# A change to a kernel

A Trainium2 kernel in Tile for eight cores. Each change is traced through the code before it is run; then its result is given, and at the end why.

## The inputs

From the reference program:

~~~python
kernel_name = 'mk_cond_resid_d4_seqx_r2_b9a6c9'
~~~

The reference program's inputs, by name, type and shape, before any split over the cores:

~~~text
x: bfloat16 [128, 128, 2048]
cond_128: bfloat16 [128, 128]
fside_S_0: bfloat16 [128]
L0_cond_weight: bfloat16 [128, 32, 9]
L0_cond_c_weight: bfloat16 [128, 128]
L1_cond_W0: bfloat16 [128, 128]
L1_cond_b0: bfloat16 [128]
L1_cond_W1: bfloat16 [128, 128]
L1_cond_b1: bfloat16 [128]
L1_cond_W2: bfloat16 [128, 8]
L1_cond_b2: bfloat16 [8]
L1_cond_weight: bfloat16 [8, 128, 128, 1]
L1_cond_bias_k: bfloat16 [8, 128]
L2_cond_W0: bfloat16 [128, 128]
L2_cond_b0: bfloat16 [128]
L2_cond_W1: bfloat16 [128, 128]
L2_cond_b1: bfloat16 [128]
L2_cond_W2: bfloat16 [128, 8]
L2_cond_b2: bfloat16 [8]
L2_cond_weight: bfloat16 [8, 128, 128, 1]
L2_cond_bias_k: bfloat16 [8, 128]
L3_cond_weight: bfloat16 [128, 32, 9]
L3_cond_c_weight: bfloat16 [128, 128]
~~~

## The kernel

This version passes the check below.

~~~python
import ml_dtypes
import numpy as np
from concourse import bass, mybir
from concourse.libnrt import ArmIdentity, get_dma_mask_from_physical
NB = 18
NSLOT = 2
NARMS = 128
L = 2048
BF = mybir.dt.bfloat16
F32 = mybir.dt.float32
ACTF = mybir.ActivationFunctionType
ALU = mybir.AluOpType
ET = mybir.EngineType
def input_shard_spec():
    return {}
def _routes():
    arms = [ArmIdentity(k, n=NARMS) for k in range(NARMS)]
    phys = {a.logical: a for a in arms}
    return arms, phys
def kernel(tc, ins, outs):
    nc = tc.nc
    out = outs[0]
    x = ins["x"]
    ident_np = np.eye(128, dtype=np.float32).astype(ml_dtypes.bfloat16)
    ident_dram = nc.inline_tensor(ident_np, name="ident_const")
    from contextlib import ExitStack
    es = ExitStack()
    with es:
        pool = es.enter_context(tc.tile_pool(name="keep", bufs=1))
        work = es.enter_context(tc.tile_pool(name="work", bufs=2))
        pbig = es.enter_context(tc.tile_pool(name="pbig", bufs=6, space=bass.MemoryType.PSUM))
        psml = es.enter_context(tc.tile_pool(name="psml", bufs=2, space=bass.MemoryType.PSUM))
        pid = nc.partition_id()
        rbuf = pool.tile([128, NSLOT, 7, L], BF, name="rbuf")
        o_t = [pool.tile([128, L], BF, name=f"o{i}") for i in range(NB)]
        T_t = [pool.tile([128, 4, L + 8], BF, name=f"T{i}") for i in range(2)]
        P_t = [pool.tile([128, 4, 514], BF, name=f"P{i}") for i in range(2)]
        def bsel(r):
            return pid * 2 + r if r < 2 else pid * 16 + (r - 2)
        def load_x(r):
            T = T_t[r % 2]
            src = x[bass.ds(bsel(r), 1), :, :].rearrange("o (g c) l -> c (o g) l", g=4)
            for k in range(4):
                nc.sync.dma_start(out=T[k * 32 : (k + 1) * 32, :, 4 - k : 4 - k + L], in_=src)
        ident = pool.tile([128, 128], BF, name="ident")
        nc.scalar.dma_start(out=ident[:], in_=ident_dram[:])
        cond = pool.tile([NB, 128], BF, name="cond")
        nc.sync.dma_start(out=cond[0:2, :], in_=ins["cond_128"][bass.ds(pid * 2, 2), :])
        nc.sync.dma_start(out=cond[2:NB, :], in_=ins["cond_128"][bass.ds(pid * 16, 16), :])
        W0, W1, W2, b0, b1, b2r, wk, bk = {}, {}, {}, {}, {}, {}, {}, {}
        for i, ln in ((0, "L1"), (1, "L2")):
            W0[i] = pool.tile([128, 128], BF, name=f"W0_{i}")
            nc.scalar.dma_start(out=W0[i][:], in_=ins[f"{ln}_cond_W0"][:, :])
            W1[i] = pool.tile([128, 128], BF, name=f"W1_{i}")
            nc.scalar.dma_start(out=W1[i][:], in_=ins[f"{ln}_cond_W1"][:, :])
            W2[i] = pool.tile([128, 8], BF, name=f"W2_{i}")
            nc.scalar.dma_start(out=W2[i][:], in_=ins[f"{ln}_cond_W2"][:, :])
            b2r[i] = pool.tile([1, 8], BF, name=f"b2r_{i}")
            nc.scalar.dma_start(out=b2r[i][:], in_=ins[f"{ln}_cond_b2"][:].unsqueeze(0))
            bk[i] = pool.tile([8, 128], BF, name=f"bk_{i}")
            nc.scalar.dma_start(out=bk[i][:], in_=ins[f"{ln}_cond_bias_k"][:, :])
        colb = pool.tile([128, 8], BF, name="colb")
        colf = pool.tile([128, 8], F32, name="colf")
        for j, nm in enumerate(["L1_cond_b0", "L2_cond_b0", "L1_cond_b1", "L2_cond_b1", "fside_S_0"]):
            nc.gpsimd.dma_start(out=colb[:, j : j + 1], in_=ins[nm][:].unsqueeze(1))
        nc.vector.tensor_copy(colf[:, 0:5], colb[:, 0:5])
        load_x(0)
        wn = {}
        cw = {}
        for i, ln in ((0, "L0"), (1, "L3")):
            wn[i] = pool.tile([128, 32, 9], BF, name=f"wn_{i}")
            nc.sync.dma_start(out=wn[i][:], in_=ins[f"{ln}_cond_weight"][:, :, :])
            cw[i] = pool.tile([128, 128], BF, name=f"cw_{i}")
            nc.sync.dma_start(out=cw[i][:], in_=ins[f"{ln}_cond_c_weight"][:, :])
        for i, ln in ((0, "L1"), (1, "L2")):
            wk[i] = pool.tile([128, 8, 128], BF, name=f"wk_{i}")
            nc.sync.dma_start(
                out=wk[i][:], in_=ins[f"{ln}_cond_weight"][:, :, :, :].rearrange("k o i u -> o k (i u)")
            )
        for T in T_t:
            nc.gpsimd.memset(T[:, :, 0:4], 0.0)
            nc.gpsimd.memset(T[:, :, L : L + 8], 0.0)
        for P in P_t:
            nc.gpsimd.memset(P[:, :, 0:1], 0.0)
            nc.gpsimd.memset(P[:, :, 513:514], 0.0)
        def ps_small(shape, dt, name):
            return psml.tile(shape, dt, name=name, tag="psml")
        S = pool.tile([128, 4, 32], BF, name="S")
        for g in range(4):
            q = slice(32 * g, 32 * g + 32)
            nc.vector.tensor_copy(S[q, :, :], ident[q, q].unsqueeze(1).broadcast_to([32, 4, 32]))
        G = pool.tile([128, 4], F32, name="G")
        nc.vector.memset(G[:], 0.0)
        for g in range(4):
            nc.vector.memset(G[32 * g : 32 * g + 32, g : g + 1], 1.0)
        ones = pool.tile([NB, 128], F32, name="ones")
        nc.vector.memset(ones[:], 1.0)
        onesb = pool.tile([1, NB], BF, name="onesb")
        nc.vector.memset(onesb[:], 1.0)
        pt = ps_small([128, NB], BF, "pt")
        nc.tensor.transpose(pt[:], cond[:], ident[0:NB, 0:NB])
        condT = pool.tile([128, NB], BF, name="condT")
        nc.vector.tensor_copy(condT[:], pt[:])
        ph = ps_small([128, 2, NB], F32, "ph")
        for i in (0, 1):
            nc.tensor.matmul(ph[:, i, :], lhsT=W0[i][:], rhs=condT[:], start=True, stop=True)
        h1 = pool.tile([128, 2, NB], BF, name="h1")
        for i in (0, 1):
            nc.scalar.activation(h1[:, i, :], ph[:, i, :], ACTF.Gelu, bias=colf[:, i : i + 1])
        ph2 = ps_small([128, 2, NB], F32, "ph2")
        for i in (0, 1):
            nc.tensor.matmul(ph2[:, i, :], lhsT=W1[i][:], rhs=h1[:, i, :], start=True, stop=True)
        h2 = pool.tile([128, 2, NB], BF, name="h2")
        for i in (0, 1):
            nc.scalar.activation(h2[:, i, :], ph2[:, i, :], ACTF.Gelu, bias=colf[:, 2 + i : 3 + i])
        pl = ps_small([NB, 2, 8], F32, "pl")
        for i in (0, 1):
            nc.tensor.matmul(pl[:, i, :], lhsT=h2[:, i, :], rhs=W2[i][:], start=True, stop=False)
            nc.tensor.matmul(pl[:, i, :], lhsT=onesb[:], rhs=b2r[i][:], start=False, stop=True)
        nmax = pool.tile([NB, 2], F32, name="nmax")
        nc.vector.tensor_reduce(nmax[:], pl[:], axis=mybir.AxisListType.X, op=ALU.max, negate=True)
        ex = pool.tile([NB, 2, 8], F32, name="ex")
        sm = pool.tile([NB, 2], F32, name="sm")
        for i in (0, 1):
            nc.scalar.activation(
                ex[:, i, :], pl[:, i, :], ACTF.Exp, bias=nmax[:, i : i + 1], accum_out=sm[:, i : i + 1]
            )
        rs = pool.tile([NB, 2], F32, name="rs")
        nc.vector.reciprocal(rs[:], sm[:])
        att = pool.tile([NB, 2, 8], F32, name="att")
        attb = pool.tile([NB, 2, 8], BF, name="attb")
        for i in (0, 1):
            nc.vector.tensor_scalar(att[:, i, :], ex[:, i, :], rs[:, i : i + 1], None, op0=ALU.mult)
        nc.vector.tensor_copy(attb[:], att[:])
        D = pool.tile([NB, 2, NB, 8], F32, name="D")
        for i in (0, 1):
            nc.vector.tensor_tensor(
                D[:, i, :, :],
                att[:, i, :].unsqueeze(1).broadcast_to([NB, NB, 8]),
                ident[0:NB, 0:NB].unsqueeze(2).broadcast_to([NB, NB, 8]),
                op=ALU.mult,
            )
        pa = ps_small([128, 2 * NB * 8], F32, "pa")
        nc.tensor.matmul(pa[:], lhsT=ones[:], rhs=D[:].rearrange("p a b c -> p (a b c)"), start=True, stop=True)
        abc = pool.tile([128, 2, NB, 8], F32, name="abc")
        nc.vector.tensor_copy(abc[:].rearrange("p a b c -> p (a b c)"), pa[:])
        pT = ps_small([8, 2, NB], BF, "pT")
        for i in (0, 1):
            nc.tensor.transpose(pT[:, i, :], attb[:, i, :], ident[0:NB, 0:NB])
        attT = pool.tile([8, 2, NB], BF, name="attT")
        nc.vector.tensor_copy(attT[:], pT[:])
        pb = ps_small([128, 2, NB], F32, "pb")
        for i in (0, 1):
            nc.tensor.matmul(pb[:, i, :], lhsT=bk[i][:], rhs=attT[:, i, :], start=True, stop=True)
        b1v = pool.tile([128, NB], BF, name="b1v")
        nc.vector.tensor_copy(b1v[:], pb[:, 0, :])
        b2v = pool.tile([128, NB], F32, name="b2v")
        nc.vector.tensor_copy(b2v[:], pb[:, 1, :])
        Wt = [pool.tile([128, 3, 128], BF, name="Wt0"), pool.tile([128, 12, 128], BF, name="Wt3")]
        for i, t0s in ((0, [0, 4, 8]), (1, list(range(-3, 9)))):
            wp = pool.tile([128, 16, 32], BF, name=f"wp_{i}")
            nc.gpsimd.memset(wp[:, 0:3, :], 0.0)
            nc.gpsimd.memset(wp[:, 12:16, :], 0.0)
            nc.gpsimd.tensor_copy(wp[:, 3:12, :], wn[i][:].rearrange("p c t -> p t c"))
            for a in range(0, len(t0s), 4):
                n = min(4, len(t0s) - a)
                pw = ps_small([128, n, 128], BF, "pw")
                for b in range(n):
                    t0 = t0s[a + b] + 3
                    nc.tensor.transpose(
                        pw[:, b, :], wp[:, t0 : t0 + 4, :].rearrange("p t c -> p (t c)"), ident[:]
                    )
                nc.vector.tensor_copy(Wt[i][:, a : a + n, :], pw[:])
        I4 = S[0:32, :, :].rearrange("p a b -> p (a b)")
        nc.vector.tensor_tensor(Wt[0][0:32, 1, :], Wt[0][0:32, 1, :], I4, op=ALU.add)
        for jp in range(4):
            q = slice(32 * jp, 32 * jp + 32)
            v = Wt[1][q, 4 - jp + 3, :]
            nc.vector.tensor_tensor(v, v, S[q, :, :].rearrange("p a b -> p (a b)"), op=ALU.add)
        pc = ps_small([128, 2, 128], BF, "pc")
        for i in (0, 1):
            nc.tensor.transpose(pc[:, i, :], cw[i][:], ident[:])
        cwT = pool.tile([128, 2, 128], BF, name="cwT")
        nc.vector.tensor_copy(cwT[:], pc[:])
        pbb = ps_small([128, 2, NB], F32, "pbb")
        for i in (0, 1):
            nc.tensor.matmul(pbb[:, i, :], lhsT=cwT[:, i, :], rhs=condT[:], start=True, stop=True)
        bias = pool.tile([128, 2, NB], F32, name="bias")
        nc.vector.tensor_scalar(bias[:], pbb[:], colf[:, 4:5], None, op0=ALU.add)
        w2T = pool.tile([128, 8, 128], BF, name="w2T")
        for a in (0, 4):
            pw = ps_small([128, 4, 128], BF, "pw2")
            for b in range(4):
                nc.tensor.transpose(pw[:, b, :], wk[1][:, a + b, :], ident[:])
            nc.vector.tensor_copy(w2T[:, a : a + 4, :], pw[:])
        def mm4(o, lhsT, rhs):
            for g in range(4):
                q = slice(32 * g, 32 * g + 32)
                nc.tensor.matmul(o[q], lhsT=lhsT[:, q], rhs=rhs, start=True, stop=True)
        def mix_mats(r):
            mats = []
            for i, w in ((0, wk[0]), (1, w2T)):
                acc = work.tile([128, 128], F32, name=f"acc{i}")
                m = work.tile([128, 128], BF, name=f"m{i}")
                for k in range(8):
                    nc.vector.scalar_tensor_tensor(
                        m[:] if k == 7 else acc[:],
                        w[:, k, :],
                        abc[:, i, r, k : k + 1],
                        ident[:] if k == 0 else acc[:],
                        op0=ALU.mult,
                        op1=ALU.add,
                    )
                mats.append(m)
            pm = ps_small([128, 128 + 8], F32, "pm")
            mm4(pm[:, 0:128], mats[0], mats[1][:])
            mm4(pm[:, 128:129], mats[1], b1v[:, r : r + 1])
            MT = work.tile([128, 128], BF, name="MT")
            nc.scalar.copy(MT[:], pm[:, 0:128])
            t = work.tile([128, 1], F32, name="t")
            nc.vector.tensor_tensor(t[:], pm[:, 128:129], b2v[:, r : r + 1], op=ALU.add)
            r4 = work.tile([128, 4], BF, name="r4")
            nc.vector.tensor_scalar(r4[:], G[:], t[:], None, op0=ALU.mult)
            p4 = ps_small([128, 4], F32, "p4")
            mm4(p4[:], S[:].rearrange("p a b -> p (a b)"), r4[:])
            bm = work.tile([128, 4], F32, name="bm")
            nc.vector.tensor_copy(bm[:], p4[:])
            return MT, bm
        def evac(eng, o, i, b):
            if eng == "A":
                nc.scalar.activation(o, i, ACTF.Identity, bias=b)
            else:
                nc.vector.tensor_scalar(o, i, b, None, op0=ALU.add)
        def pbig_tile(name):
            return pbig.tile([128, 512], F32, name=name, tag="pbig")
        def conv0(r):
            T = T_t[r % 2]
            y = work.tile([128, 4, 512], BF, name="y")
            for c in range(4):
                ps = pbig_tile("ps0")
                for q in range(3):
                    for g in range(4):
                        nc.tensor.matmul(
                            ps[32 * g : 32 * g + 32, :],
                            lhsT=Wt[0][:, q, 32 * g : 32 * g + 32],
                            rhs=T[:, g, c * 512 + 4 * q : c * 512 + 4 * q + 512],
                            start=q == 0,
                            stop=q == 2,
                        )
                evac(
                    "AADA"[c],
                    y[:, :, c * 128 : (c + 1) * 128].rearrange("p j m -> p m j"),
                    ps[:].rearrange("p (m j) -> p m j", j=4),
                    bias[:, 0, r : r + 1],
                )
            return y
        def mix(r, y, MT, bm):
            P = P_t[r % 2]
            for g in range(4):
                ps = pbig_tile("ps1")
                for j in range(4):
                    nc.tensor.matmul(
                        ps[32 * j : 32 * j + 32, :],
                        lhsT=MT[:, 32 * g : 32 * g + 32],
                        rhs=y[:, j, :],
                        start=True,
                        stop=True,
                    )
                evac("ADAA"[g], P[:, g, 1:513], ps[:], bm[:, g : g + 1])
        def conv3(r):
            P = P_t[r % 2]
            ov = o_t[r][:].rearrange("p (m j) -> p m j", j=4)
            for jp in range(4):
                ps = pbig_tile("ps3")
                for s in range(3):
                    t0 = 4 * (s - 1) - jp + 4 + 3
                    for g in range(4):
                        nc.tensor.matmul(
                            ps[32 * g : 32 * g + 32, :],
                            lhsT=Wt[1][:, t0, 32 * g : 32 * g + 32],
                            rhs=P[:, g, s : s + 512],
                            start=s == 0,
                            stop=s == 2,
                        )
                evac("ADAA"[jp], ov[:, :, jp], ps[:], bias[:, 1, r : r + 1])
        def batches(lo, hi):
            for r in range(lo, hi):
                if r + 1 < hi:
                    load_x(r + 1)
                MT, bm = mix_mats(r)
                y = conv0(r)
                if r > lo:
                    conv3(r - 1)
                mix(r, y, MT, bm)
            conv3(hi - 1)
        arms, phys = _routes()
        with tc.collective(replica_groups=[list(range(8))], shared_outs=[rbuf[:]], sems=2 * NSLOT) as cc:
            recv, credit = cc.sems[:NSLOT], cc.sems[NSLOT:]
            batches(0, 2)
            with tc.If(pid > 0):
                load_x(2)
                batches(2, NB)
            for arm in tc.SwitchCoreId(engines=[ET.Pool, ET.SP], n=NARMS):
                rank = arm.logical % 8
                base = arm.logical - rank
                root = phys[base]
                if rank != 0:
                    mask = get_dma_mask_from_physical(int(arm), int(root))
                    for r in range(NB):
                        s = r % NSLOT
                        if r >= NSLOT:
                            cc.wait_inc(credit[s], 1, block_collective=True)
                        cc.remote_dma(
                            rbuf[:, s, rank - 1, :],
                            o_t[r][:],
                            remote_sem=recv[s],
                            pid=root.pa.pnc,
                            routing_id=root.pa.rid,
                            dma_engine_mask=mask,
                        )
                else:
                    peers = [phys[base + p] for p in range(1, 8)]
                    tot = sum(bin(get_dma_mask_from_physical(int(q), int(arm))).count("1") for q in peers)
                    for r in range(2):
                        nc.sync.dma_start(out=out[r, :, :], in_=o_t[r][:])
                    for r in range(NB):
                        s = r % NSLOT
                        cc.wait_inc(recv[s], tot, acquire=[rbuf[:, s, :, :]])
                        for p in range(1, 8):
                            b = 2 * p + r if r < 2 else 16 * p + r - 2
                            nc.sync.dma_start(out=out[b, :, :], in_=rbuf[:, s, p - 1, :])
                        if r + NSLOT < NB:
                            for q in peers:
                                m = get_dma_mask_from_physical(int(arm), int(q))
                                cc.remote_sem_update(
                                    credit[s],
                                    pid=q.pa.pnc,
                                    routing_id=q.pa.rid,
                                    dma_engine_mask=m & -m,
                                    release=[rbuf[:, s, :, :]],
                                )
~~~

## The check

Each version is built for the chip and then run in the instruction-level simulator with its race detector on. The run must end, and the outputs must be finite and agree with the reference within bounds. A version can fail by a data race, a semaphore race, a deadlock, NaN or inf, wrong values, a read of memory that it has not written, or a refusal by the build. The simulator fills memory that was never written with NaN and refuses most reads of bytes that still belong to an earlier tile. Tile gives a tile its slot at its first write; tiles of one tag take their slots in the order in which the code first writes them, while other ready work may be reordered; a deadlock over slots is found when the kernel is built. The race detector takes semaphore waits and drains, with what follows from them, as order. Queue order serves between TensorE's matmuls and transposes, except in the row-tile case below; on another engine it does not order a compute instruction's write after an earlier compute instruction's read, whatever the distance. It also counts as data races, when nothing orders them, two engines on one PSUM bank and 32-partition quadrant, reads included; two matmuls from different row tiles of one tiling mode into one bank and quadrant; and two Pool instructions in which different Q7 cores both read or both write the same 16 partitions, the cores being counted from each operand's start partition. A wait on an engine's compute instruction covers its earlier compute instructions. Most reads of SBUF or PSUM bytes last written under another tensor's name are refused, padding included.

## Change 1, to the kernel above

~~~diff
--- before.py
+++ after.py
@@ -1,90 +1,95 @@
-import ml_dtypes
-import numpy as np
+from contextlib import ExitStack
 from concourse import bass, mybir
 from concourse.libnrt import ArmIdentity, get_dma_mask_from_physical
+from concourse.masks import make_identity
 NB = 18
-NSLOT = 2
+NSLOT = 4
+NRING = 9
 NARMS = 128
 L = 2048
+H = L // 4
 BF = mybir.dt.bfloat16
 F32 = mybir.dt.float32
 ACTF = mybir.ActivationFunctionType
 ALU = mybir.AluOpType
+AX = mybir.AxisListType
 ET = mybir.EngineType
 def input_shard_spec():
     return {}
 def _routes():
     arms = [ArmIdentity(k, n=NARMS) for k in range(NARMS)]
-    phys = {a.logical: a for a in arms}
-    return arms, phys
+    return {a.logical: a for a in arms}
 def kernel(tc, ins, outs):
     nc = tc.nc
     out = outs[0]
     x = ins["x"]
-    ident_np = np.eye(128, dtype=np.float32).astype(ml_dtypes.bfloat16)
-    ident_dram = nc.inline_tensor(ident_np, name="ident_const")
-    from contextlib import ExitStack
-    es = ExitStack()
-    with es:
+    with ExitStack() as es:
         pool = es.enter_context(tc.tile_pool(name="keep", bufs=1))
         work = es.enter_context(tc.tile_pool(name="work", bufs=2))
+        xpool = es.enter_context(tc.tile_pool(name="xp", bufs=2))
         pbig = es.enter_context(tc.tile_pool(name="pbig", bufs=6, space=bass.MemoryType.PSUM))
         psml = es.enter_context(tc.tile_pool(name="psml", bufs=2, space=bass.MemoryType.PSUM))
-        pid = nc.partition_id()
-        rbuf = pool.tile([128, NSLOT, 7, L], BF, name="rbuf")
-        o_t = [pool.tile([128, L], BF, name=f"o{i}") for i in range(NB)]
-        T_t = [pool.tile([128, 4, L + 8], BF, name=f"T{i}") for i in range(2)]
-        P_t = [pool.tile([128, 4, 514], BF, name=f"P{i}") for i in range(2)]
-        def bsel(r):
-            return pid * 2 + r if r < 2 else pid * 16 + (r - 2)
-        def load_x(r):
-            T = T_t[r % 2]
-            src = x[bass.ds(bsel(r), 1), :, :].rearrange("o (g c) l -> c (o g) l", g=4)
-            for k in range(4):
-                nc.sync.dma_start(out=T[k * 32 : (k + 1) * 32, :, 4 - k : 4 - k + L], in_=src)
-        ident = pool.tile([128, 128], BF, name="ident")
-        nc.scalar.dma_start(out=ident[:], in_=ident_dram[:])
-        cond = pool.tile([NB, 128], BF, name="cond")
-        nc.sync.dma_start(out=cond[0:2, :], in_=ins["cond_128"][bass.ds(pid * 2, 2), :])
-        nc.sync.dma_start(out=cond[2:NB, :], in_=ins["cond_128"][bass.ds(pid * 16, 16), :])
-        W0, W1, W2, b0, b1, b2r, wk, bk = {}, {}, {}, {}, {}, {}, {}, {}
+        def ps_small(shape, dt, name):
+            return psml.tile(shape, dt, name=name, tag="psml")
+        pid_sp = nc.sync.partition_id()
+        cond = pool.tile([128, 128], BF, name="cond")
+        nc.scalar.dma_start(out=cond[:], in_=ins["cond_128"][:, :])
+        W0, W1 = {}, {}
         for i, ln in ((0, "L1"), (1, "L2")):
             W0[i] = pool.tile([128, 128], BF, name=f"W0_{i}")
             nc.scalar.dma_start(out=W0[i][:], in_=ins[f"{ln}_cond_W0"][:, :])
+        for i, ln in ((0, "L1"), (1, "L2")):
             W1[i] = pool.tile([128, 128], BF, name=f"W1_{i}")
             nc.scalar.dma_start(out=W1[i][:], in_=ins[f"{ln}_cond_W1"][:, :])
-            W2[i] = pool.tile([128, 8], BF, name=f"W2_{i}")
-            nc.scalar.dma_start(out=W2[i][:], in_=ins[f"{ln}_cond_W2"][:, :])
-            b2r[i] = pool.tile([1, 8], BF, name=f"b2r_{i}")
-            nc.scalar.dma_start(out=b2r[i][:], in_=ins[f"{ln}_cond_b2"][:].unsqueeze(0))
-            bk[i] = pool.tile([8, 128], BF, name=f"bk_{i}")
-            nc.scalar.dma_start(out=bk[i][:], in_=ins[f"{ln}_cond_bias_k"][:, :])
-        colb = pool.tile([128, 8], BF, name="colb")
-        colf = pool.tile([128, 8], F32, name="colf")
-        for j, nm in enumerate(["L1_cond_b0", "L2_cond_b0", "L1_cond_b1", "L2_cond_b1", "fside_S_0"]):
-            nc.gpsimd.dma_start(out=colb[:, j : j + 1], in_=ins[nm][:].unsqueeze(1))
-        nc.vector.tensor_copy(colf[:, 0:5], colb[:, 0:5])
-        load_x(0)
-        wn = {}
-        cw = {}
+        xn = {}
+        def load_x(r, p):
+            b = p * 2 + r if r < 2 else p * 16 + (r - 2)
+            xn[r] = xpool.tile([128, L], BF, name="xn")
+            nc.sync.dma_start(out=xn[r][:], in_=x[bass.ds(b, 1), :, :].rearrange("o c l -> (o c) l"))
+        load_x(0, pid_sp)
+        wn, cw, wk = {}, {}, {}
         for i, ln in ((0, "L0"), (1, "L3")):
             wn[i] = pool.tile([128, 32, 9], BF, name=f"wn_{i}")
-            nc.sync.dma_start(out=wn[i][:], in_=ins[f"{ln}_cond_weight"][:, :, :])
             cw[i] = pool.tile([128, 128], BF, name=f"cw_{i}")
-            nc.sync.dma_start(out=cw[i][:], in_=ins[f"{ln}_cond_c_weight"][:, :])
+        for i in (0, 1):
+            wk[i] = pool.tile([128, 8, 129], BF, name=f"wk_{i}")
+        wsrc = [ins[f"{ln}_cond_weight"][:, :, :, :].rearrange("k o i u -> o k (i u)") for ln in ("L1", "L2")]
+        nc.sync.dma_start(out=wn[0][:], in_=ins["L0_cond_weight"][:, :, :])
+        nc.sync.dma_start(out=wk[0][:, :, 0:128], in_=wsrc[0])
+        nc.sync.dma_start(out=cw[0][:], in_=ins["L0_cond_c_weight"][:, :])
+        nc.sync.dma_start(out=wk[1][:, :, 0:128], in_=wsrc[1])
+        load_x(1, pid_sp)
+        nc.sync.dma_start(out=wn[1][:], in_=ins["L3_cond_weight"][:, :, :])
+        nc.sync.dma_start(out=cw[1][:], in_=ins["L3_cond_c_weight"][:, :])
+        ident = pool.tile([128, 129], BF, name="ident")
+        nc.gpsimd.memset(ident[:, 128:129], 0.0)
+        make_identity(nc, ident[:, 0:128])
+        ident_sq = ident[:, 0:128]
+        brow = pool.tile([1, 5, 128], BF, name="brow")
+        for j, nm in enumerate(["L1_cond_b0", "L2_cond_b0", "L1_cond_b1", "L2_cond_b1"]):
+            nc.gpsimd.dma_start(out=brow[:, j, :], in_=ins[nm][:].unsqueeze(0))
+        W2 = pool.tile([128, 2, 8], BF, name="W2")
+        b2row = pool.tile([1, 2, 8], BF, name="b2row")
+        bk = pool.tile([8, 2, 128], BF, name="bk")
         for i, ln in ((0, "L1"), (1, "L2")):
-            wk[i] = pool.tile([128, 8, 128], BF, name=f"wk_{i}")
-            nc.sync.dma_start(
-                out=wk[i][:], in_=ins[f"{ln}_cond_weight"][:, :, :, :].rearrange("k o i u -> o k (i u)")
-            )
-        for T in T_t:
-            nc.gpsimd.memset(T[:, :, 0:4], 0.0)
-            nc.gpsimd.memset(T[:, :, L : L + 8], 0.0)
-        for P in P_t:
+            nc.gpsimd.dma_start(out=W2[:, i, :], in_=ins[f"{ln}_cond_W2"][:, :])
+        for i, ln in ((0, "L1"), (1, "L2")):
+            nc.gpsimd.dma_start(out=b2row[:, i, :], in_=ins[f"{ln}_cond_b2"][:].unsqueeze(0))
+        nc.gpsimd.dma_start(out=brow[:, 4, :], in_=ins["fside_S_0"][:].unsqueeze(0))
+        for i, ln in ((0, "L1"), (1, "L2")):
+            nc.gpsimd.dma_start(out=bk[:, i, :], in_=ins[f"{ln}_cond_bias_k"][:, :])
+        onesb = pool.tile([1, 128], BF, name="onesb")
+        nc.vector.memset(onesb[:], 1.0)
+        warm = pool.tile([1, 8], F32, name="warm")
+        nc.scalar.activation(warm[:], onesb[:, 0:8], ACTF.Gelu)
+        pid = nc.partition_id()
+        rbuf = pool.tile([128, NSLOT, 7, L], BF, name="rbuf")
+        o_ring = [pool.tile([128, L], BF, name=f"o{i}") for i in range(NRING)]
+        X_t = [pool.tile([128, 4, 514], BF, name=f"X{i}") for i in range(2)]
+        P_t = [pool.tile([128, 4, 514], BF, name=f"P{i}") for i in range(2)]
+        for P in X_t + P_t:
             nc.gpsimd.memset(P[:, :, 0:1], 0.0)
             nc.gpsimd.memset(P[:, :, 513:514], 0.0)
-        def ps_small(shape, dt, name):
-            return psml.tile(shape, dt, name=name, tag="psml")
         S = pool.tile([128, 4, 32], BF, name="S")
         for g in range(4):
             q = slice(32 * g, 32 * g + 32)
@@ -93,171 +98,217 @@
         nc.vector.memset(G[:], 0.0)
         for g in range(4):
             nc.vector.memset(G[32 * g : 32 * g + 32, g : g + 1], 1.0)
-        ones = pool.tile([NB, 128], F32, name="ones")
-        nc.vector.memset(ones[:], 1.0)
-        onesb = pool.tile([1, NB], BF, name="onesb")
-        nc.vector.memset(onesb[:], 1.0)
-        pt = ps_small([128, NB], BF, "pt")
-        nc.tensor.transpose(pt[:], cond[:], ident[0:NB, 0:NB])
+        pt = ps_small([128, 128], BF, "pt")
+        nc.tensor.transpose(pt[:], cond[:], ident_sq)
         condT = pool.tile([128, NB], BF, name="condT")
-        nc.vector.tensor_copy(condT[:], pt[:])
-        ph = ps_small([128, 2, NB], F32, "ph")
+        nc.vector.tensor_copy(condT[:, 0:2], pt[:, bass.ds(pid * 2, 2)])
+        nc.vector.tensor_copy(condT[:, 2:NB], pt[:, bass.ds(pid * 16, 16)])
+        def mlp(W, src, rows, name):
+            ph = ps_small([128, 2, NB], F32, "p" + name)
+            for i in (0, 1):
+                nc.tensor.matmul(ph[:, i, :], lhsT=W[i][:], rhs=src(i), start=True, stop=False)
+                nc.tensor.matmul(
+                    ph[:, i, :], lhsT=brow[:, rows + i, :], rhs=onesb[:, 0:NB], start=False, stop=True
+                )
+            h = pool.tile([128, 2, NB], BF, name=name)
+            nc.scalar.activation(h[:], ph[:], ACTF.Gelu)
+            return h
+        h1 = mlp(W0, lambda i: condT[:], 0, "h1")
+        h2 = mlp(W1, lambda i: h1[:, i, :], 2, "h2")
+        ex = pool.tile([128, 2, NB, 8], F32, name="ex")
+        rs = pool.tile([128, 2, NB], F32, name="rs")
+        def softmax(r0, n):
+            lg = ps_small([128, 2, n, 8], F32, "lg")
+            direct = n <= 2
+            for i in (0, 1):
+                for r in range(n):
+                    if direct:
+                        nc.tensor.matmul(
+                            lg[:, i, r, :], lhsT=onesb[:], rhs=b2row[:, i, :], start=True, stop=False
+                        )
+                    nc.tensor.matmul(
+                        lg[:, i, r, :],
+                        lhsT=h2[:, i, r0 + r : r0 + r + 1].broadcast_to([128, 128]),
+                        rhs=W2[:, i, :],
+                        start=not direct,
+                        stop=True,
+                    )
+            mx = pool.tile([128, 2, n], F32, name=f"mx{r0}")
+            d = pool.tile([128, 2, n, 8], F32, name=f"d{r0}", tag="d")
+            src = lg
+            if not direct:
+                pb2 = ps_small([128, 2, 8], F32, "pb2")
+                nc.tensor.matmul(pb2[:], lhsT=onesb[:], rhs=b2row[:], start=True, stop=True)
+                b2all = pool.tile([128, 2, 8], F32, name="b2all")
+                nc.vector.tensor_copy(b2all[:], pb2[:])
+                nc.vector.tensor_tensor(
+                    d[:], lg[:], b2all[:].unsqueeze(2).broadcast_to([128, 2, n, 8]), op=ALU.add
+                )
+                src = d
+            nc.vector.tensor_reduce(mx[:], src[:], axis=AX.X, op=ALU.max)
+            nc.vector.tensor_tensor(
+                d[:], src[:], mx[:].unsqueeze(3).broadcast_to([128, 2, n, 8]), op=ALU.subtract
+            )
+            t = pool.tile([128, 2, n, 8], F32, name=f"t{r0}", tag="t")
+            nc.scalar.activation(t[:], d[:], ACTF.Tanh, scale=0.5)
+            nc.vector.tensor_scalar(d[:], t[:], -1.0, 1.0, op0=ALU.mult, op1=ALU.add)
+            e = ex[:, :, r0 : r0 + n, :]
+            nc.vector.reciprocal(d[:], d[:])
+            nc.vector.scalar_tensor_tensor(e, t[:], 1.0, d[:], op0=ALU.add, op1=ALU.mult)
+            nc.vector.tensor_reduce(mx[:], e, axis=AX.X, op=ALU.add)
+            nc.vector.reciprocal(rs[:, :, r0 : r0 + n], mx[:])
+        softmax(0, 2)
+        Wt = [pool.tile([128, 12, 128], BF, name=f"Wt{i}") for i in (0, 1)]
+        def conv_weights(i, eng, evs):
+            wp = pool.tile([128, 16, 32], BF, name=f"wp_{i}", tag="wp")
+            nc.gpsimd.memset(wp[:, 0:3, :], 0.0)
+            nc.gpsimd.memset(wp[:, 12:16, :], 0.0)
+            eng.tensor_copy(wp[:, 3:12, :], wn[i][:].rearrange("p c t -> p t c"))
+            eng.tensor_tensor(wp[:, 7, :], wp[:, 7, :], S[:, 0, :], op=ALU.add)
+            for a in range(0, 12, 4):
+                pw = pbig.tile([128, 4, 128], BF, name="pw", tag="pbig")
+                for b in range(4):
+                    nc.tensor.transpose(
+                        pw[:, b, :],
+                        wp[:, a + b : a + b + 4, :].rearrange("p t c -> p (t c)"),
+                        ident_sq,
+                    )
+                if evs[a // 4] == "A":
+                    nc.scalar.copy(Wt[i][:, a : a + 4, :], pw[:])
+                else:
+                    nc.vector.tensor_copy(Wt[i][:, a : a + 4, :], pw[:])
+        conv_weights(0, nc.vector, "ADA")
+        bias = pool.tile([128, 2, NB], F32, name="bias")
+        def conv_bias(i):
+            pc = ps_small([128, 128], BF, "pc")
+            nc.tensor.transpose(pc[:], cw[i][:], ident_sq)
+            cwT = pool.tile([128, 128], BF, name=f"cwT{i}")
+            nc.vector.tensor_copy(cwT[:], pc[:])
+            pb = ps_small([128, NB], F32, "pb")
+            nc.tensor.matmul(pb[:], lhsT=cwT[:], rhs=condT[:], start=True, stop=False)
+            nc.tensor.matmul(pb[:], lhsT=brow[:, 4, :], rhs=onesb[:, 0:NB], start=False, stop=True)
+            nc.vector.tensor_copy(bias[:, i, :], pb[:])
+        conv_bias(0)
+        pk = ps_small([128, 2, 8], BF, "pk")
         for i in (0, 1):
-            nc.tensor.matmul(ph[:, i, :], lhsT=W0[i][:], rhs=condT[:], start=True, stop=True)
-        h1 = pool.tile([128, 2, NB], BF, name="h1")
-        for i in (0, 1):
-            nc.scalar.activation(h1[:, i, :], ph[:, i, :], ACTF.Gelu, bias=colf[:, i : i + 1])
-        ph2 = ps_small([128, 2, NB], F32, "ph2")
-        for i in (0, 1):
-            nc.tensor.matmul(ph2[:, i, :], lhsT=W1[i][:], rhs=h1[:, i, :], start=True, stop=True)
-        h2 = pool.tile([128, 2, NB], BF, name="h2")
-        for i in (0, 1):
-            nc.scalar.activation(h2[:, i, :], ph2[:, i, :], ACTF.Gelu, bias=colf[:, 2 + i : 3 + i])
-        pl = ps_small([NB, 2, 8], F32, "pl")
-        for i in (0, 1):
-            nc.tensor.matmul(pl[:, i, :], lhsT=h2[:, i, :], rhs=W2[i][:], start=True, stop=False)
-            nc.tensor.matmul(pl[:, i, :], lhsT=onesb[:], rhs=b2r[i][:], start=False, stop=True)
-        nmax = pool.tile([NB, 2], F32, name="nmax")
-        nc.vector.tensor_reduce(nmax[:], pl[:], axis=mybir.AxisListType.X, op=ALU.max, negate=True)
-        ex = pool.tile([NB, 2, 8], F32, name="ex")
-        sm = pool.tile([NB, 2], F32, name="sm")
-        for i in (0, 1):
-            nc.scalar.activation(
-                ex[:, i, :], pl[:, i, :], ACTF.Exp, bias=nmax[:, i : i + 1], accum_out=sm[:, i : i + 1]
+            nc.tensor.transpose(pk[:, i, :], bk[:, i, :], ident[0:8, 0:8])
+        nc.vector.tensor_copy(wk[0][:, :, 128], pk[:, 0, :])
+        bk2 = pool.tile([128, 8], F32, name="bk2")
+        nc.vector.tensor_copy(bk2[:], pk[:, 1, :])
+        b2rep = pool.tile([128, 4, NB], F32, name="b2rep")
+        def mix_bias(r0, n):
+            rr = slice(r0, r0 + n)
+            pr = pool.tile([128, n, 8], F32, name=f"pr{r0}", tag="t")
+            nc.vector.tensor_tensor(
+                pr[:], ex[:, 1, rr, :], bk2[:].unsqueeze(1).broadcast_to([128, n, 8]), op=ALU.mult
             )
-        rs = pool.tile([NB, 2], F32, name="rs")
-        nc.vector.reciprocal(rs[:], sm[:])
-        att = pool.tile([NB, 2, 8], F32, name="att")
-        attb = pool.tile([NB, 2, 8], BF, name="attb")
-        for i in (0, 1):
-            nc.vector.tensor_scalar(att[:, i, :], ex[:, i, :], rs[:, i : i + 1], None, op0=ALU.mult)
-        nc.vector.tensor_copy(attb[:], att[:])
-        D = pool.tile([NB, 2, NB, 8], F32, name="D")
-        for i in (0, 1):
+            bv = pool.tile([128, n], F32, name=f"bv{r0}")
+            nc.vector.tensor_reduce(bv[:], pr[:], axis=AX.X, op=ALU.add)
+            nc.vector.tensor_tensor(bv[:], bv[:], rs[:, 1, rr], op=ALU.mult)
+            gb = pool.tile([128, 4, n], BF, name=f"gb{r0}")
             nc.vector.tensor_tensor(
-                D[:, i, :, :],
-                att[:, i, :].unsqueeze(1).broadcast_to([NB, NB, 8]),
-                ident[0:NB, 0:NB].unsqueeze(2).broadcast_to([NB, NB, 8]),
+                gb[:],
+                G[:].unsqueeze(2).broadcast_to([128, 4, n]),
+                bv[:].unsqueeze(1).broadcast_to([128, 4, n]),
                 op=ALU.mult,
             )
-        pa = ps_small([128, 2 * NB * 8], F32, "pa")
-        nc.tensor.matmul(pa[:], lhsT=ones[:], rhs=D[:].rearrange("p a b c -> p (a b c)"), start=True, stop=True)
-        abc = pool.tile([128, 2, NB, 8], F32, name="abc")
-        nc.vector.tensor_copy(abc[:].rearrange("p a b c -> p (a b c)"), pa[:])
-        pT = ps_small([8, 2, NB], BF, "pT")
-        for i in (0, 1):
-            nc.tensor.transpose(pT[:, i, :], attb[:, i, :], ident[0:NB, 0:NB])
-        attT = pool.tile([8, 2, NB], BF, name="attT")
-        nc.vector.tensor_copy(attT[:], pT[:])
-        pb = ps_small([128, 2, NB], F32, "pb")
-        for i in (0, 1):
-            nc.tensor.matmul(pb[:, i, :], lhsT=bk[i][:], rhs=attT[:, i, :], start=True, stop=True)
-        b1v = pool.tile([128, NB], BF, name="b1v")
-        nc.vector.tensor_copy(b1v[:], pb[:, 0, :])
-        b2v = pool.tile([128, NB], F32, name="b2v")
-        nc.vector.tensor_copy(b2v[:], pb[:, 1, :])
-        Wt = [pool.tile([128, 3, 128], BF, name="Wt0"), pool.tile([128, 12, 128], BF, name="Wt3")]
-        for i, t0s in ((0, [0, 4, 8]), (1, list(range(-3, 9)))):
-            wp = pool.tile([128, 16, 32], BF, name=f"wp_{i}")
-            nc.gpsimd.memset(wp[:, 0:3, :], 0.0)
-            nc.gpsimd.memset(wp[:, 12:16, :], 0.0)
-            nc.gpsimd.tensor_copy(wp[:, 3:12, :], wn[i][:].rearrange("p c t -> p t c"))
-            for a in range(0, len(t0s), 4):
-                n = min(4, len(t0s) - a)
-                pw = ps_small([128, n, 128], BF, "pw")
-                for b in range(n):
-                    t0 = t0s[a + b] + 3
-                    nc.tensor.transpose(
-                        pw[:, b, :], wp[:, t0 : t0 + 4, :].rearrange("p t c -> p (t c)"), ident[:]
-                    )
-                nc.vector.tensor_copy(Wt[i][:, a : a + n, :], pw[:])
-        I4 = S[0:32, :, :].rearrange("p a b -> p (a b)")
-        nc.vector.tensor_tensor(Wt[0][0:32, 1, :], Wt[0][0:32, 1, :], I4, op=ALU.add)
-        for jp in range(4):
-            q = slice(32 * jp, 32 * jp + 32)
-            v = Wt[1][q, 4 - jp + 3, :]
-            nc.vector.tensor_tensor(v, v, S[q, :, :].rearrange("p a b -> p (a b)"), op=ALU.add)
-        pc = ps_small([128, 2, 128], BF, "pc")
-        for i in (0, 1):
-            nc.tensor.transpose(pc[:, i, :], cw[i][:], ident[:])
-        cwT = pool.tile([128, 2, 128], BF, name="cwT")
-        nc.vector.tensor_copy(cwT[:], pc[:])
-        pbb = ps_small([128, 2, NB], F32, "pbb")
-        for i in (0, 1):
-            nc.tensor.matmul(pbb[:, i, :], lhsT=cwT[:, i, :], rhs=condT[:], start=True, stop=True)
-        bias = pool.tile([128, 2, NB], F32, name="bias")
-        nc.vector.tensor_scalar(bias[:], pbb[:], colf[:, 4:5], None, op0=ALU.add)
-        w2T = pool.tile([128, 8, 128], BF, name="w2T")
-        for a in (0, 4):
-            pw = ps_small([128, 4, 128], BF, "pw2")
-            for b in range(4):
-                nc.tensor.transpose(pw[:, b, :], wk[1][:, a + b, :], ident[:])
-            nc.vector.tensor_copy(w2T[:, a : a + 4, :], pw[:])
-        def mm4(o, lhsT, rhs):
+            p4 = ps_small([128, 4, n], F32, "p4")
+            nc.tensor.matmul(p4[:], lhsT=S[:].rearrange("p a b -> p (a b)"), rhs=gb[:], start=True, stop=True)
+            nc.vector.tensor_copy(b2rep[:, :, rr], p4[:])
+        def mix_mats(r):
+            dg = pool.tile([128, 2, 8, 128], BF, name="dg", tag="dg")
+            pa = ps_small([128, 272], F32, "pa")
+            for i in (0, 1):
+                for k in range(8):
+                    nc.vector.tensor_scalar(
+                        dg[:, i, k, :], ident_sq, ex[:, i, r, k : k + 1], None, op0=ALU.mult
+                    )
+                for k in range(8):
+                    if i == 0:
+                        nc.tensor.matmul(
+                            pa[:, 0:129], lhsT=dg[:, 0, k, :], rhs=wk[0][:, k, :], start=k == 0, stop=k == 7
+                        )
+                    else:
+                        nc.tensor.matmul(
+                            pa[:, 132:260],
+                            lhsT=wk[1][:, k, 0:128],
+                            rhs=dg[:, 1, k, :],
+                            start=k == 0,
+                            stop=k == 7,
+                        )
+            m0 = work.tile([128, 129], BF, name="m0")
+            m1 = work.tile([128, 128], BF, name="m1")
+            nc.vector.scalar_tensor_tensor(
+                m0[:], pa[:, 0:129], rs[:, 0, r : r + 1], ident[:], op0=ALU.mult, op1=ALU.add
+            )
+            nc.vector.scalar_tensor_tensor(
+                m1[:], pa[:, 132:260], rs[:, 1, r : r + 1], ident_sq, op0=ALU.mult, op1=ALU.add
+            )
+            pm = ps_small([128, 132], F32, "pm")
+            nc.tensor.matmul(pm[:, 0:128], lhsT=m0[:, 0:128], rhs=m1[:], start=True, stop=True)
             for g in range(4):
-                q = slice(32 * g, 32 * g + 32)
-                nc.tensor.matmul(o[q], lhsT=lhsT[:, q], rhs=rhs, start=True, stop=True)
-        def mix_mats(r):
-            mats = []
-            for i, w in ((0, wk[0]), (1, w2T)):
-                acc = work.tile([128, 128], F32, name=f"acc{i}")
-                m = work.tile([128, 128], BF, name=f"m{i}")
-                for k in range(8):
-                    nc.vector.scalar_tensor_tensor(
-                        m[:] if k == 7 else acc[:],
-                        w[:, k, :],
-                        abc[:, i, r, k : k + 1],
-                        ident[:] if k == 0 else acc[:],
-                        op0=ALU.mult,
-                        op1=ALU.add,
-                    )
-                mats.append(m)
-            pm = ps_small([128, 128 + 8], F32, "pm")
-            mm4(pm[:, 0:128], mats[0], mats[1][:])
-            mm4(pm[:, 128:129], mats[1], b1v[:, r : r + 1])
+                for j in range(4):
+                    nc.tensor.matmul(
+                        pm[32 * j : 32 * j + 32, 128 + g : 129 + g],
+                        lhsT=m1[:, 32 * g : 32 * g + 32],
+                        rhs=m0[:, 128:129],
+                        start=True,
+                        stop=True,
+                    )
             MT = work.tile([128, 128], BF, name="MT")
             nc.scalar.copy(MT[:], pm[:, 0:128])
-            t = work.tile([128, 1], F32, name="t")
-            nc.vector.tensor_tensor(t[:], pm[:, 128:129], b2v[:, r : r + 1], op=ALU.add)
-            r4 = work.tile([128, 4], BF, name="r4")
-            nc.vector.tensor_scalar(r4[:], G[:], t[:], None, op0=ALU.mult)
-            p4 = ps_small([128, 4], F32, "p4")
-            mm4(p4[:], S[:].rearrange("p a b -> p (a b)"), r4[:])
             bm = work.tile([128, 4], F32, name="bm")
-            nc.vector.tensor_copy(bm[:], p4[:])
+            nc.vector.tensor_tensor(bm[:], pm[:, 128:132], b2rep[:, :, r], op=ALU.add)
             return MT, bm
         def evac(eng, o, i, b):
             if eng == "A":
-                nc.scalar.activation(o, i, ACTF.Identity, bias=b)
+                if b is None:
+                    nc.scalar.copy(o, i)
+                else:
+                    nc.scalar.activation(o, i, ACTF.Identity, bias=b)
+            elif b is None:
+                nc.vector.tensor_copy(o, i)
             else:
                 nc.vector.tensor_scalar(o, i, b, None, op0=ALU.add)
         def pbig_tile(name):
-            return pbig.tile([128, 512], F32, name=name, tag="pbig")
-        def conv0(r):
-            T = T_t[r % 2]
-            y = work.tile([128, 4, 512], BF, name="y")
-            for c in range(4):
-                ps = pbig_tile("ps0")
-                for q in range(3):
+            return pbig.tile([128, H], F32, name=name, tag="pbig")
+        def poly(r):
+            X = X_t[r % 2]
+            xv = xn[r][:].rearrange("p (m j) -> p j m", j=4)
+            for g in range(4):
+                ps = pbig_tile("psx")
+                for j in range(4):
+                    nc.tensor.matmul(
+                        ps[32 * j : 32 * j + 32, :],
+                        lhsT=ident[:, 32 * g : 32 * g + 32],
+                        rhs=xv[:, j, :],
+                        start=True,
+                        stop=True,
+                    )
+                evac("ADAD"[g], X[:, g, 1:513], ps[:], None)
+        def conv(i, src, dst, b, engs):
+            for jp in range(4):
+                ps = pbig_tile("psc")
+                for s in range(3):
                     for g in range(4):
                         nc.tensor.matmul(
                             ps[32 * g : 32 * g + 32, :],
-                            lhsT=Wt[0][:, q, 32 * g : 32 * g + 32],
-                            rhs=T[:, g, c * 512 + 4 * q : c * 512 + 4 * q + 512],
-                            start=q == 0,
-                            stop=q == 2,
+                            lhsT=Wt[i][:, 4 * s - jp + 3, 32 * g : 32 * g + 32],
+                            rhs=src[:, g, s : s + H],
+                            start=s == 0,
+                            stop=s == 2,
                         )
-                evac(
-                    "AADA"[c],
-                    y[:, :, c * 128 : (c + 1) * 128].rearrange("p j m -> p m j"),
-                    ps[:].rearrange("p (m j) -> p m j", j=4),
-                    bias[:, 0, r : r + 1],
-                )
-            return y
-        def mix(r, y, MT, bm):
-            P = P_t[r % 2]
+                evac(engs[jp], dst(jp), ps[:], b)
+        ys, mats = {}, {}
+        def conv0(r):
+            y = work.tile([128, 4, H], BF, name="y")
+            ys[r] = y
+            conv(0, X_t[r % 2], lambda jp: y[:, jp, :], bias[:, 0, r : r + 1], "ADAA")
+        def mix(r):
+            P, y = P_t[r % 2], ys.pop(r)
+            MT, bm = mats.pop(r)
             for g in range(4):
-                ps = pbig_tile("ps1")
+                ps = pbig_tile("psm")
                 for j in range(4):
                     nc.tensor.matmul(
                         ps[32 * j : 32 * j + 32, :],
@@ -266,64 +317,65 @@
                         start=True,
                         stop=True,
                     )
-                evac("ADAA"[g], P[:, g, 1:513], ps[:], bm[:, g : g + 1])
+                evac("ADAD"[g], P[:, g, 1:513], ps[:], bm[:, g : g + 1])
         def conv3(r):
-            P = P_t[r % 2]
-            ov = o_t[r][:].rearrange("p (m j) -> p m j", j=4)
-            for jp in range(4):
-                ps = pbig_tile("ps3")
-                for s in range(3):
-                    t0 = 4 * (s - 1) - jp + 4 + 3
-                    for g in range(4):
-                        nc.tensor.matmul(
-                            ps[32 * g : 32 * g + 32, :],
-                            lhsT=Wt[1][:, t0, 32 * g : 32 * g + 32],
-                            rhs=P[:, g, s : s + 512],
-                            start=s == 0,
-                            stop=s == 2,
-                        )
-                evac("ADAA"[jp], ov[:, :, jp], ps[:], bias[:, 1, r : r + 1])
-        def batches(lo, hi):
+            ov = o_ring[r % NRING][:].rearrange("p (m j) -> p m j", j=4)
+            conv(1, P_t[r % 2], lambda jp: ov[:, :, jp], bias[:, 1, r : r + 1], "ADAA")
+        def segment(lo, hi, first=None):
+            if first is None:
+                for r in range(lo, min(lo + 2, hi)):
+                    load_x(r, pid)
+            poly(lo)
+            conv0(lo)
+            mats[lo] = mix_mats(lo)
+            if lo + 1 < hi:
+                poly(lo + 1)
+            if first:
+                first()
             for r in range(lo, hi):
+                mix(r)
                 if r + 1 < hi:
-                    load_x(r + 1)
-                MT, bm = mix_mats(r)
-                y = conv0(r)
-                if r > lo:
-                    conv3(r - 1)
-                mix(r, y, MT, bm)
-            conv3(hi - 1)
-        arms, phys = _routes()
+                    conv0(r + 1)
+                    mats[r + 1] = mix_mats(r + 1)
+                if r + 2 < hi:
+                    load_x(r + 2, pid)
+                    poly(r + 2)
+                conv3(r)
+        def rest():
+            conv_weights(1, nc.gpsimd, "DAD")
+            mix_bias(0, 2)
+            conv_bias(1)
+            softmax(2, NB - 2)
+            mix_bias(2, NB - 2)
+        phys = _routes()
         with tc.collective(replica_groups=[list(range(8))], shared_outs=[rbuf[:]], sems=2 * NSLOT) as cc:
             recv, credit = cc.sems[:NSLOT], cc.sems[NSLOT:]
-            batches(0, 2)
-            with tc.If(pid > 0):
-                load_x(2)
-                batches(2, NB)
-            for arm in tc.SwitchCoreId(engines=[ET.Pool, ET.SP], n=NARMS):
-                rank = arm.logical % 8
-                base = arm.logical - rank
-                root = phys[base]
-                if rank != 0:
-                    mask = get_dma_mask_from_physical(int(arm), int(root))
-                    for r in range(NB):
-                        s = r % NSLOT
-                        if r >= NSLOT:
-                            cc.wait_inc(credit[s], 1, block_collective=True)
-                        cc.remote_dma(
-                            rbuf[:, s, rank - 1, :],
-                            o_t[r][:],
-                            remote_sem=recv[s],
-                            pid=root.pa.pnc,
-                            routing_id=root.pa.rid,
-                            dma_engine_mask=mask,
-                        )
-                else:
+            def exchange(lo, hi):
+                for arm in tc.SwitchCoreId(engines=[ET.Pool, ET.SP], n=NARMS):
+                    rank = arm.logical % 8
+                    base = arm.logical - rank
+                    root = phys[base]
+                    if rank != 0:
+                        mask = get_dma_mask_from_physical(int(arm), int(root))
+                        for r in range(lo, hi):
+                            s = r % NSLOT
+                            if r >= NSLOT:
+                                cc.wait_inc(credit[s], 1, block_collective=True)
+                            cc.remote_dma(
+                                rbuf[:, s, rank - 1, :],
+                                o_ring[r % NRING][:],
+                                remote_sem=recv[s],
+                                pid=root.pa.pnc,
+                                routing_id=root.pa.rid,
+                                dma_engine_mask=mask,
+                            )
+                        continue
                     peers = [phys[base + p] for p in range(1, 8)]
                     tot = sum(bin(get_dma_mask_from_physical(int(q), int(arm))).count("1") for q in peers)
-                    for r in range(2):
-                        nc.sync.dma_start(out=out[r, :, :], in_=o_t[r][:])
-                    for r in range(NB):
+                    if lo == 0:
+                        for r in range(2):
+                            nc.sync.dma_start(out=out[r, :, :], in_=o_ring[r][:])
+                    for r in range(lo, hi):
                         s = r % NSLOT
                         cc.wait_inc(recv[s], tot, acquire=[rbuf[:, s, :, :]])
                         for p in range(1, 8):
@@ -339,3 +391,10 @@
                                     dma_engine_mask=m & -m,
                                     release=[rbuf[:, s, :, :]],
                                 )
+            segment(0, 2, first=rest)
+            with tc.If(pid > 0):
+                segment(2, NRING)
+            exchange(0, NRING)
+            with tc.If(pid > 0):
+                segment(NRING, NB)
+            exchange(NRING, NB)
~~~

### Trace

**Step 1. The diff in order.**
- Header: `NSLOT` becomes 4 and `NRING = 9` is new. `xpool` (bufs=2) is new, as is `make_identity`.
- Loads: `cond` is loaded whole, `xn` replaces the shifted `T_t`, `wk` widens to 129 columns, and biases become rows in `brow`.
- Setup: `X_t` and `P_t` edges are zeroed. `condT` is cut from PSUM at a `pid` offset.
- `mlp` and `softmax` are new; exp is built from tanh. Tags `d` and `t` have one slot each.
- `conv_weights` uses tag `wp` and PSUM tag `pbig`. `conv_bias`, the `pk` transposes and `mix_bias` (writing `b2rep`) follow.
- `mix_mats` uses tag `dg` and PSUM tiles `pa` and `pm`.
- `poly`, `conv`, `segment` and `rest` reorder the work. `exchange` runs twice, over 0..8 and 9..17.

**Step 2. SBUF space.** Bytes per partition: `rbuf` 4·7·4096 = 114688; `o_ring` 9·4096 = 36864 (151552); `X_t`/`P_t` 4·4112 (168000); `xn` 8192 (176192); `wn` 1152, `wk` 4128, `Wt` 6144, `wp` 1024 (188640); `dg` 4096, `y` 8192 (200928); `ex` 1152, `W0`/`W1` 1024, `cond` 256, `cw` 512, `ident` 258, `brow` 1280 (205410); `bk` 512, `onesb` 256, `S` 256, `b2rep` 288, `bias` 144, tags `d` and `t` 2048, `m0`/`m1`/`MT` 1540, `cwT` 512 (210966). The small tiles (`condT`, `h1`, `h2`, `W2`, `rs`, `mx`, `gb` and so on) add 924, giving 211890. Rounding each to 32 bytes adds about 400, so about 212290. The Trainium skill's SBUF page leaves about 208 KiB, 212992 bytes, after the descriptor scratch. It fits by roughly 700 bytes. `make_identity`'s body is not printed, so any tile in it is unknown.

**Step 3. `condT` from PSUM.** `pt[:, bass.ds(pid * 16, 16)]` with pid 7 covers columns 112..127 of 128. The read is bf16 at an even byte offset, which is element aligned. `pt` is written completely by the transpose of the fully loaded `cond`.

**Step 4. Accumulation in `mlp`.** For i = 0, `start=True` is followed by the K = 1 bias matmul with `start=False`. Only then does i = 1 start and clear the bank's bits. Does that damage group 0? Its last matmul has already been issued, and matmuls complete in order, so its data stays.

**Step 5. `softmax`.** For n = 2, each (i, r) region gets the `b2row` start and then one accumulate before the next start. For n = 16, `start=not direct` is True and nothing accumulates; `lg` is 256 fp32 values, within a bank. The subtraction has one PSUM input (`lg`) and one SBUF input (`mx`). With t = tanh(x/2) and x ≤ 0, (1+t)/(1−t) equals exp(x), the denominator lying in [1, 2]. `lg` and `pb2` together need two `psml` slots, and `pb2` is freed by its copy.

**Step 6. One-slot tags.** Tag `t` is first written by `t0`, `pr0`, `t2`, `pr2` in code order, each last read before its successor. Tag `d` goes `d0` then `d2`; `wp_0` precedes `wp_1`. No cycle appears.

**Step 7. Who writes `b2rep` before `mix_mats` reads it?** The read is `nc.vector.tensor_tensor(bm[:], pm[:, 128:132], b2rep[:, :, r], op=ALU.add)`. The only write is in `mix_bias`: `nc.vector.tensor_copy(b2rep[:, :, rr], p4[:])`. Creation is `b2rep = pool.tile([128, 4, NB], F32, name="b2rep")`, with no memset.

The calls of `mix_bias` are `mix_bias(0, 2)` and `mix_bias(2, NB - 2)`, both inside `rest()`. No call stands at the top level: after its definition the text goes straight to `def mix_mats`.

`rest` runs only through `segment(0, 2, first=rest)`. In that call, `first` is not None, so the loads are skipped. Then come `poly(0)`, `conv0(0)`, `mats[lo] = mix_mats(lo)` with lo = 0, `poly(1)`, and only then `if first: first()`.

So `mix_mats(0)` emits its read of `b2rep[:, :, 0]` before any instruction that writes `b2rep` has been traced. Could the scheduler move the write ahead? Tile tracks dependences from access history in code order: the later copy to `b2rep[:, :, 0:2]` is a write after that read and must stay behind it. The read thus meets 4 unwritten floats per partition, strided by 18. It happens on all eight cores, outside any `If`.

**Step 8. Are the other late inputs affected?** `mix_mats(0)` also reads `ex` and `rs` for r = 0, written by `softmax(0, 2)`, and `wk[0][:, :, 128]`, written by the `pk` copy. `conv0(0)` reads `bias[:, 0, 0:1]`, written by `conv_bias(0)`, and `Wt[0]` from `conv_weights(0, ...)`. These are all earlier. `mix_mats(1)` runs inside the loop, after `rest`, so its column is written. `conv3(0)` reads `bias[:, 1, ...]` and `Wt[1]` after `rest` too. Only r = 0 of `b2rep` is early.

**Step 9. `mix_mats` PSUM.** The `pa` groups at columns 0..128 and 132..259 run one after the other, all with K = 128. `pm` starts are single matmuls. Both reads come after completed groups.

**Step 10. `poly`, `conv` and the rings.** With s = 2, jp = 0 the weight index is 11, and with s = 0, jp = 3 it is 0; both lie in 12. `src[:, g, 2:514]` ends at the zeroed edge column. `xn` for r = 4 takes the slot of r = 2 after `poly(2)`. `o_ring[0]` is rewritten at r = 9, after the first `exchange` in code order, with that DMA's read tracked by Tile.

**Step 11. Credits.** Slot 0 is first reused at r = 4. The root updates credits for r + 4 < 18, that is r = 0..13, and each peer waits for r = 4..17: 14 each way. Credits given at r = 5..8 serve the second `exchange`. The counts agree.

**Step 12. Weighing.** The early read of `b2rep` is certain on every schedule and comes at the first batch. If it were somehow tolerated, NaN would enter `bm` and then P and the output. The tight space of step 2 is a lesser risk. The forecast is a refused read of never-written memory at `b2rep[:, :, 0]`.

Verdict before the run: it reads memory that it has not written, or goes out of bounds (chance of passing: 4 in 100).

### Result

The version read memory that it had not written, or went out of bounds.

~~~text
concourse.bass_interp.WorkerFailure: Worker process crashed during simulation: 1 (exit code 1), 2 (exit code 1), 3 (exit code 1), 4 (exit code 1), 5 (exit code 1), 6 (exit code 1), 7 (exit code 1), 8 (exit code 1)
Worker 1 raised RuntimeError: Attempt to read data for sbuf tensor b2rep_283 (id: 56) accessed memory that's uninitialized
(The other workers' errors are in this exception's `raised`, and on stderr.)
~~~

## Trying a fix

Step 7 found this fault: the refused tensor `b2rep_283` is the tile `b2rep`, read in `mix_mats(0)` before `rest` calls `mix_bias(0, 2)`. Workers 1 to 8 fail alike. The repair calls `mix_bias(0, 2)` once its inputs exist, ahead of every `mix_mats`.

~~~diff
--- before.py
+++ after.py
@@ -216,4 +216,5 @@
             nc.tensor.matmul(p4[:], lhsT=S[:].rearrange("p a b -> p (a b)"), rhs=gb[:], start=True, stop=True)
             nc.vector.tensor_copy(b2rep[:, :, rr], p4[:])
+        mix_bias(0, 2)
         def mix_mats(r):
             dg = pool.tile([128, 2, 8, 128], BF, name="dg", tag="dg")
@@ -344,5 +345,4 @@
         def rest():
             conv_weights(1, nc.gpsimd, "DAD")
-            mix_bias(0, 2)
             conv_bias(1)
             softmax(2, NB - 2)
~~~

`softmax(0, 2)`, `bk2`, `S` and `G` all precede the moved call, so columns 0 and 1 of `b2rep` are written before `mix_mats(0)` and `mix_mats(1)`; `rest` still writes the other 16. No tile is added, and tag `t` keeps its order `t0`, `pr0`, `t2`, `pr2`. The remaining risk is a fault that the crash hid, most likely in the two exchanges or in the values of the rewritten arithmetic. A pass is more likely than not. Chance of passing: 77 in 100.

The patched version passed the check.

The pass confirms that `b2rep[:, :, 0]` is now written before its read, and it shows no second fault; the patched version was not run on a chip. The patch cures the fault. It gives up only the place of `mix_bias(0, 2)` in `rest`, behind `poly(1)` in code order. The line just before `segment(0, 2, first=rest)` looks equally suitable. "Workers 1 to 8 fail alike" is wider than the message: all eight exit with code 1, but only worker 1's error is printed.

## Why change 1 failed

Where no other core's transfer fills them, the bytes of a tile that an instruction reads have, for most reads, to be written by something earlier in code order, since dependences come from access history and a later write waits behind an earlier read. The rule follows from the message and that order. The kernel before the change kept it: `b2v` was filled in setup, ahead of `batches(0, 2)`. By the same order a chip would add whatever bytes SBUF held to batch 0's mix bias; that was not run.

The trace in hindsight. Step 7 decided it: the sole writer, the place of `first()`, and a dependence that keeps the copy behind the read. Step 8 correctly limits the early read to r = 0.

Step 2's count of 924 for the small tiles is right. The tiles it sums are `condT` 36, `h1` and `h2` 144, `W2` and `b2row` 64, `rs` 144, `mx` 144, `b2all` 64, `bk2` 32, `bv` 72, `gb` 144, `G` 16, `warm` 32 and two `bm` 32: 924 bytes. The listed rows before it also hold: 210966.

One statement in step 5 is too wide: "The subtraction has one PSUM input (`lg`) and one SBUF input (`mx`)" is true only for n = 2. For n = 16 the code sets `src = d`, so both inputs of the subtraction are in SBUF, and `lg` is read by the add before it; the forecast does not rest on this.

The runs settle that the build found space; `make_identity`'s unprinted body was step 2's open point. The pass of the patched version also bears out step 11's matching credit counts.

To carry over. When setup work is deferred into a callback run partway through the first segment, list the part of each tile that only the callback writes and check that nothing traced before the callback reads that part. Other parts of the same tile may be read: `mix_mats(0)` reads `ex[:, :, 0, :]`, though `rest` later writes `ex` from column 2 on.
